# A change to a kernel

A Trainium2 kernel in Tile. Each change is traced through the code before it is run; then its result is given, and at the end why.

## The inputs

From the reference program:

~~~python
kernel_name = 'mk_seq_postln_d2_jaxref_r8_8b5587'
~~~

The reference program's inputs, by name, type and shape:

~~~text
L0_attn_x: float32 [16, 256, 128]
L0_attn_Wq: float32 [128, 128]
L0_attn_Wk: float32 [128, 128]
L0_attn_Wv: float32 [128, 128]
L0_attn_Eq: float32 [129, 8]
L0_attn_Ek: float32 [129, 8]
L0_attn_Ev: float32 [129, 8]
L0_ffn_Wqkv: float32 [6, 128, 3072]
L0_ffn_q_scale: float32 [6, 64]
L0_ffn_k_scale: float32 [6, 64]
L0_ffn_Wo: float32 [6, 1024, 128]
L0_ffn_ln_g: float32 [6, 128]
L0_ffn_ln_b: float32 [6, 128]
L0_ffn_W1: float32 [6, 128, 682]
L0_ffn_b1: float32 [6, 682]
L0_ffn_W2: float32 [6, 341, 128]
L0_ffn_b2: float32 [6, 128]
L1_attn_Wqkv: float32 [128, 384]
L1_attn_bqkv: float32 [384]
L1_attn_Wout: float32 [128, 128]
L1_attn_bout: float32 [128]
L1_ffn_gate_w: float32 [128, 8]
L1_ffn_w1: float32 [8, 128, 64]
L1_ffn_b1: float32 [8, 64]
L1_ffn_w2: float32 [8, 64, 128]
L1_ffn_b2: float32 [8, 128]
~~~

## The kernel

This version passes the check below. Parts that the changes do not touch are left out, as marked.

~~~python
import math
from contextlib import ExitStack
from types import SimpleNamespace
import numpy as np
import concourse.bass as bass
import concourse.tile as tile
from concourse import mybir
from concourse.masks import make_identity
from concourse._compat import with_exitstack
F32 = mybir.dt.float32
AF = mybir.ActivationFunctionType
ALU = mybir.AluOpType
AX = mybir.AxisListType
PSUM = bass.MemoryType.PSUM
DRAM = bass.MemoryType.DRAM
P = 128
NB, S, D = 16, 256, 128
NT = S // P
H, HD = 16, 8
MAXD = 64
NREL = 2 * MAXD + 1
NEXT = 2 * S - 1
NTAB = 2 * S - 16
DEPTH = 6
DH = 64
INNER = H * DH
DI = 341
WIN = 32
QK_SCALE = 8.0
NE, EC = 8, 64
LN_EPS = 1e-5
NEG = -1e30
def shape_constants():
    f = np.float32
    c = {}
    r = np.arange(NREL)[:, None]
    u = np.clip(np.arange(NEXT) - (S - 1), -MAXD, MAXD)[None, :] + MAXD
    c["c_asc"] = (r == u).astype(f)
    c["c_desc"] = np.ascontiguousarray(c["c_asc"][:, ::-1])
    sel = np.zeros((HD, 16, 16, HD), f)
# ... lines 41 to 44 left out
    ss = np.zeros((16, HD, 8, P), f)
    for j in range(16):
        for g in range(8):
            ss[j, :, g, 16 * g + j] = 1
    c["sumsel"] = ss.reshape(P, 8 * P)
    c["seld"] = np.tile(np.eye(HD, dtype=f), (16, 1))
    c["dmask"] = np.repeat(np.eye(16, dtype=f), HD, axis=0)
    c["anti"] = np.ascontiguousarray(np.eye(P, dtype=f)[::-1])
    half = np.arange(0, DH, 2, dtype=f)
    inv_freq = (f(1.0) / np.power(f(10000.0), half / f(DH))).astype(f)
    t = np.arange(S, dtype=f)
    fr = t[:, None] * inv_freq[None, :]
    fr = np.concatenate([fr, fr], -1)
    base = ((half + f(0.4 * DH)) / f(1.4 * DH)).astype(f)
    power = (t - f(S // 2)) / f(WIN // 2)
    scale = np.power(base[None, :], power[:, None]).astype(f)
    scale = np.concatenate([scale, scale], -1)
    inv = (f(1.0) / scale).astype(f)
    sign = np.where(np.arange(DH) < DH // 2, f(-1), f(1))[None, :]
    cos, sin = np.cos(fr).astype(f), np.sin(fr).astype(f) * sign
    rot = np.stack([cos * scale, sin * scale, cos * inv, sin * inv])
    c["rot"] = np.ascontiguousarray(
# ... lines 67 to 76 stand in the diff
    )
    es = np.zeros((NE, NE // 2, 2, EC), f)
    for e in range(NE):
        es[e, e // 2, e % 2, :] = 1
    c["esel"] = es.reshape(NE, (NE // 2) * 2 * EC)
    low = (np.arange(NE)[None, :] < np.arange(NE)[:, None]).astype(f)
    c["lower"] = np.ascontiguousarray(np.tile(low.reshape(1, -1), (P, 1)))
    return {k: np.ascontiguousarray(v, dtype=f) for k, v in c.items()}
def bcast(ap, shape):
    return ap.to_broadcast(list(shape))
@with_exitstack
def transformer_kernel(ctx: ExitStack, tc: tile.TileContext, I, out: bass.AP):
    nc = tc.nc
    V, A, G, T = nc.vector, nc.scalar, nc.gpsimd, nc.tensor
    const = ctx.enter_context(tc.tile_pool(name="const", bufs=1))
# ... lines 92 to 97 stand in the diff
        return p2.tile([P, 1024], F32, name="big")
    def small():
        return p1.tile([P, 512], F32, name="small")
    flip = [0]
    def evac(o, i):
        flip[0] += 1
        if flip[0] % 3:
            A.copy(o, i)
        else:
            V.tensor_copy(o, i)
    ident = const.tile([P, P], F32, name="ident")
    make_identity(nc, ident)
    mhalf = const.tile([P, 1], F32, name="mhalf")
    V.memset(mhalf, -0.5)
    xb = [xp.tile([P, NT, D], F32, name=f"xb{b}") for b in range(NB)]
    def inv_sqrt(o, i):
        G.tensor_tensor(o, i, bcast(mhalf, i.shape), ALU.pow)
    def layernorm(o, i):
        st = lnp.tile([P, 6], F32, name="ln_st")
        V.bn_stats(st, i)
        mv = lnp.tile([P, 2], F32, name="ln_mv")
        V.bn_aggr(mv, st)
        ve = lnp.tile([P, 1], F32, name="ln_ve")
        V.tensor_scalar_add(ve, mv[:, 1:2], LN_EPS)
        rs = lnp.tile([P, 1], F32, name="ln_rs")
        inv_sqrt(rs, ve)
# ... lines 124 to 132 stand in the diff
        w["w2"] = wp.tile([P, 3, D], F32, name="w_2")
        nc.gpsimd.dma_start(
            w["w2"][:, 0:2, :], I["L0_ffn_W2"][i, 0 : 2 * P].rearrange("(c p) f -> p c f", p=P)
        )
        nc.gpsimd.dma_start(w["w2"][0 : DI - 2 * P, 2, :], I["L0_ffn_W2"][i, 2 * P : DI])
        return w
    env = SimpleNamespace(
        big=big,
        small=small,
        evac=evac,
        ident=ident,
        inv_sqrt=inv_sqrt,
        layernorm=layernorm,
        load_layer=load_layer,
    )
    layer0 = relative_attention(tc, I, xb, env)
    with tc.tile_pool(name="xap", bufs=1) as xap:
        xa = [xap.tile([P, NT, D], F32, name=f"xa{b}") for b in range(NB)]
        local_layers(tc, I, xa, xb, layer0, env)
        causal_attention(tc, I, xa, xb, env)
        experts(tc, I, xa, out, env)
def relative_attention(tc, I, xb, env):
    nc = tc.nc
    V, A, G, T = nc.vector, nc.scalar, nc.gpsimd, nc.tensor
    big, small, evac, ident = env.big, env.small, env.evac, env.ident
    layernorm = env.layernorm
    scale = 1.0 / HD**0.5
    with ExitStack() as ctx:
        tab = ctx.enter_context(tc.tile_pool(name="r_tab", bufs=1))
        xin = ctx.enter_context(tc.tile_pool(name="r_xin", bufs=2))
# ... lines 163 to 167 left out
        wv = tab.tile([P, D], F32, name="r_wv")
        nc.sync.dma_start(wv, I["L0_attn_Wv"])
# ... lines 170 to 176 left out
        pp = tab.tile([P, NT, S], F32, name="r_pp")
        tv = tab.tile([P, 384, HD], F32, name="r_tv")
        with tc.tile_pool(name="r_setup", bufs=1) as su, tc.tile_pool(
            name="r_dram", bufs=1, space=DRAM
        ) as dr:
            for n, src in (("q", "L0_attn_Wq"), ("k", "L0_attn_Wk")):
                w = su.tile([P, D], F32, name=f"r_w{n}")
                nc.sync.dma_start(w, I[src])
                wrep[n] = tab.tile([P, H, 16, HD], F32, name=f"r_wrep{n}")
                V.tensor_copy(
                    wrep[n],
                    bcast(w.rearrange("p (h d) -> p h d", h=H).unsqueeze(2), (P, H, 16, HD)),
                )
                wpad[n] = tab.tile([P, 4, 4, 32], F32, name=f"r_wpad{n}")
                G.memset(wpad[n], 0.0)
                G.tensor_copy(
# ... lines 193 to 195 left out
            for n in ("Eq", "Ek"):
                lo = su.tile([P, HD], F32, name=f"r_{n}lo")
                hi = su.tile([1, HD], F32, name=f"r_{n}hi")
                nc.sync.dma_start(lo, I[f"L0_attn_{n}"][0:P])
                nc.sync.dma_start(hi, I[f"L0_attn_{n}"][P:NREL])
                em[n] = (lo, hi)
            for n in ("c_asc", "c_desc"):
                lo = su.tile([P, NEXT], F32, name=f"r_{n}lo")
                hi = su.tile([1, NEXT], F32, name=f"r_{n}hi")
                nc.sync.dma_start(lo, I[n][0:P])
                nc.sync.dma_start(hi, I[n][P:NREL])
                cc[n] = (lo, hi)
# ... lines 208 to 212 left out
            def toeplitz(dst, n, c):
# ... lines 214 to 227 left out
                V.tensor_copy(dst, ps[:, 0:NTAB])
# ... lines 229 to 233 left out
            for mc in range(NT):
                ps = small()
                for g in range(8):
                    o = 240 - P * mc - 16 * g
                    T.matmul(
                        ps[:, 0:S],
                        lhsT=sumsel[:, g, :],
                        rhs=prod[:, o : o + S],
# ... lines 242 to 244 left out
                V.tensor_copy(pp[:, mc, :], ps[:, 0:S])
# ... lines 246 to 249 left out
            first = S - 1 - MAXD
            last = NEXT - first - NREL
            nc.sync.dma_start(evx[0:first], bcast(ev[0:1], (first, HD)))
            nc.sync.dma_start(evx[first : first + NREL], ev)
            nc.sync.dma_start(evx[first + NREL : NEXT], bcast(ev[NREL - 1 : NREL], (last, HD)))
            win = su.tile([P, 384 * HD], F32, name="r_win")
            nc.sync.dma_start(
                win, bass.AP(evx.tensor, evx.offset, [[HD, P], [1, 384 * HD]])
            )
            tvf = tv.rearrange("p s d -> p (s d)")
            for i in range(384 * HD // 512):
                ps = small()
                T.matmul(
                    ps, lhsT=anti, rhs=win[:, i * 512 : (i + 1) * 512], start=True, stop=True
                )
                V.tensor_copy(tvf[:, i * 512 : (i + 1) * 512], ps)
        one = ctx.enter_context(tc.tile_pool(name="r_one", bufs=1))
        two = ctx.enter_context(tc.tile_pool(name="r_two", bufs=2))
        layer0 = None
        for b in range(NB):
# ... lines 270 to 319 left out
            for lc in range(NT):
# ... lines 321 to 338 left out
                for mc in range(NT):
                    for g0 in range(0, 8, 4):
                        ps = big().rearrange("p (g h j) -> p g h j", g=4, h=H)
                        for g in range(4):
                            lg = 8 * lc + g0 + g
# ... lines 344 to 352 left out
                        V.tensor_add(
# ... lines 354 to 357 left out
                            bcast(
                                pp[:, mc, ls : ls + 64]
                                .rearrange("p (g j) -> p g j", j=16)
                                .unsqueeze(2),
                                (P, 4, H, 16),
                            ),
                        )
                rq = one.tile([P, H, S], F32, name="r_rq")
                for g0 in range(0, 16, 4):
                    ps = big().rearrange("p (g h j) -> p g h j", g=4, h=H)
# ... lines 368 to 376 left out
                    A.copy(
# ... lines 378 to 380 left out
                pT = one.tile([P, NT, H, P], F32, name="r_pT")
                den = two.tile([P, H], F32, name="r_den")
                def logits(a):
                    hs = slice(4 * a, 4 * a + 4)
                    ps = big().rearrange("p (g s) -> p g s", g=4)
# ... lines 386 to 393 left out
                    lg = two.tile([P, 4, S], F32, name="r_lg")
                    V.tensor_add(lg, ps, rq[:, hs, :])
                    ps = big().rearrange("p (g s) -> p g s", g=4)
                    for g in range(4):
                        for mc in range(NT):
                            T.transpose(
                                ps[:, g, mc * P : (mc + 1) * P], rk[:, mc, 4 * a + g, :], ident
                            )
                    V.tensor_add(lg, ps, lg)
                    mx = two.tile([P, 4], F32, name="r_mx")
                    V.tensor_reduce(mx, lg, AX.X, ALU.max, negate=True)
                    nb = two.tile([P, 4], F32, name="r_nb")
                    V.tensor_scalar_mul(nb, mx, scale)
                    pr = two.tile([P, 4, S], F32, name="r_pr")
                    for g in range(4):
                        A.activation(
                            pr[:, g, :],
                            lg[:, g, :],
                            AF.Exp,
                            bias=nb[:, g : g + 1],
                            scale=scale,
                            accum_out=den[:, 4 * a + g : 4 * a + g + 1],
                        )
                    return pr
                prs = {}
                for a in range(5):
                    if a < 4:
                        prs[a] = logits(a)
                    if a:
                        for mc in range(NT):
                            ps = small().rearrange("p (g s) -> p g s", g=4)
                            for g in range(4):
                                T.transpose(
                                    ps[:, g, :], prs[a - 1][:, g, mc * P : (mc + 1) * P], ident
                                )
                            A.copy(pT[:, mc, 4 * a - 4 : 4 * a, :], ps)
                z = one.tile([P, H, P], F32, name="r_z")
                for g0 in range(0, 8, 4):
                    ps = big().rearrange("p (g h j) -> p g h j", g=4, h=H)
                    for g in range(4):
                        for mc in range(NT):
                            s0 = 16 * (8 * lc + g0 + g) - P * mc + P
                            T.matmul(
                                ps[:, g],
                                lhsT=tv[:, s0 : s0 + 16, :].rearrange("p s d -> p (s d)"),
                                rhs=pT[:, mc, :, 16 * (g0 + g) : 16 * (g0 + g + 1)],
# ... lines 440 to 442 left out
                    V.tensor_mul(
                        z[:, :, 16 * g0 : 16 * g0 + 64].rearrange("p h (g j) -> p g h j", j=16),
                        ps,
                        bcast(dmask.unsqueeze(1).unsqueeze(1), (P, 4, H, 16)),
                    )
                ps = small()
                for h in range(H):
                    o = ps[:, h * HD : (h + 1) * HD]
                    for mc in range(NT):
                        T.matmul(
                            o,
                            lhsT=pT[:, mc, h, :],
# ... lines 455 to 459 left out
                rd = two.tile([P, H], F32, name="r_rd")
                V.reciprocal(rd, den)
                y = two.tile([P, H, HD], F32, name="r_y")
                V.tensor_mul(
                    y,
                    ps[:, 0:D].rearrange("p (h d) -> p h d", h=H),
                    bcast(rd.unsqueeze(2), (P, H, HD)),
                )
                yf = y.rearrange("p h d -> p (h d)")
                V.tensor_add(yf, yf, x[:, lc, :])
                layernorm(xb[b][:, lc, :], yf)
        return layer0
def local_layers(tc, I, xa, xb, layer0, env):
    nc = tc.nc
    V, A, G, T = nc.vector, nc.scalar, nc.gpsimd, nc.tensor
    big, small, evac, ident = env.big, env.small, env.evac, env.ident
    HF = DH // 2
    NP = H // 2
    with ExitStack() as octx:
# ... lines 479 to 487 stand in the diff
            nc.sync.dma_start(
                sc[n].rearrange("p i d -> p (i d)"),
                I[f"L0_ffn_{n}_scale"].rearrange("i d -> (i d)").partition_broadcast(P),
            )
        b2 = cst.tile([P, DEPTH, D], F32, name="w_b2")
        nc.sync.dma_start(
            b2.rearrange("p i d -> p (i d)"),
            I["L0_ffn_b2"].rearrange("i d -> (i d)").partition_broadcast(P),
        )
        lng = cst.tile([P, DEPTH], F32, name="w_lng")
        lnb = cst.tile([P, DEPTH], F32, name="w_lnb")
        b1 = cst.tile([P, DEPTH, 2, 3], F32, name="w_b1")
        with nc.allow_non_contiguous_dma(reason="small vectors, one element per partition"):
            nc.sync.dma_start(lng, I["L0_ffn_ln_g"].rearrange("i p -> p i"))
            nc.sync.dma_start(lnb, I["L0_ffn_ln_b"].rearrange("i p -> p i"))
# ... lines 503 to 507 left out
                        b1[0:n, :, s, c], I["L0_ffn_b1"][:, o : o + n].rearrange("i p -> p i")
                    )
        mean = cst.tile([P, P], F32, name="w_mean")
        V.memset(mean, 1.0 / D)
        def shifted(pool, name, src, width):
            xs = pool.tile([P, width * S], F32, name=name)
            for k in range(width):
                ps = small()
                for t in range(NT):
                    T.transpose(ps[:, t * P : (t + 1) * P], src[k][:, t, :], ident)
                o = k * S
                A.copy(xs[0 : D // 2, o : o + S], ps[0 : D // 2, 0:S])
                V.tensor_copy(xs[D // 2 : D, o + 1 : o + S], ps[D // 2 : D, 0 : S - 1])
                G.memset(xs[D // 2 : D, o : o + 1], 0.0)
            return xs
# ... lines 523 to 535 stand in the diff
                    ta = one.tile([P, NT, DH], F32, name=f"a_ta{n}")
                    tb = one.tile([P, NT, DH], F32, name=f"a_tb{n}")
                    G.tensor_mul(ta, rot[:, at], bcast(s_.unsqueeze(1), (P, NT, DH)))
                    for lo, hi in ((0, HF), (HF, 0)):
                        G.tensor_mul(
                            tb[:, :, lo : lo + HF],
                            rot[:, at + 1, :, lo : lo + HF],
# ... lines 543 to 718 stand in the diff
                thr = ctx.enter_context(tc.tile_pool(name=f"f_thr{i}", bufs=3))
                NG = NB // 2
                W = 2 * S
                xn = [one.tile([P, W], F32, name=f"f_xn{g}") for g in range(NG)]
                for g in range(NG):
                    xs = shifted(two, "f_xs", xa[2 * g : 2 * g + 2], 2)
                    ps = small()
                    T.matmul(ps, lhsT=mean, rhs=xs, start=True, stop=True)
                    d = two.tile([P, W], F32, name="f_d")
                    V.tensor_sub(d, xs, ps)
                    sq = two.tile([P, W], F32, name="f_sq")
                    G.tensor_mul(sq, d, d)
                    ps = small()
                    T.matmul(ps, lhsT=mean, rhs=sq, start=True, stop=True)
                    ve = two.tile([P, W], F32, name="f_ve")
                    V.tensor_scalar_add(ve, ps, LN_EPS)
                    A.activation(ve, ve, AF.Sqrt)
                    V.reciprocal(ve, ve)
                    G.tensor_mul(d, d, ve)
                    V.tensor_scalar(
                        xn[g], d, lng[:, i : i + 1], lnb[:, i : i + 1], ALU.mult, ALU.add
                    )
                for g in range(NG):
                    hT = two.tile([P, 3, W], F32, name="f_hT")
                    for c in range(3):
# ... lines 744 to 752 left out
                        gl = thr.tile([P, W], F32, name="f_gl")
                        A.activation(gl[0:n], pg[0:n], AF.Gelu, bias=b1[0:n, i, 1, c : c + 1])
# ... lines 755 to 762 left out
                        V.scalar_tensor_tensor(
# ... lines 764 to 767 left out
                            ALU.add,
                            ALU.mult,
                        )
                    for k in range(2 * NT):
                        x = xa[2 * g + k // NT][:, k % NT, :]
# ... lines 773 to 782 left out
                        xw = thr.tile([P, D], F32, name="f_xw")
                        G.tensor_add(xw, x, b2[:, i, :])
                        V.tensor_add(x, ps[:, 0:D], xw)
def causal_attention(tc, I, xa, xb, env):
    nc = tc.nc
    V, A, G, T = nc.vector, nc.scalar, nc.gpsimd, nc.tensor
    big, small, evac, ident = env.big, env.small, env.evac, env.ident
    layernorm = env.layernorm
    scale = 1.0 / math.sqrt(HD)
    with ExitStack() as ctx:
        cst = ctx.enter_context(tc.tile_pool(name="c_cst", bufs=1))
        two = ctx.enter_context(tc.tile_pool(name="c_two", bufs=2))
        thr = ctx.enter_context(tc.tile_pool(name="c_thr", bufs=4))
        wqkv = cst.tile([P, 3 * D], F32, name="c_wqkv")
        nc.sync.dma_start(wqkv, I["L1_attn_Wqkv"])
        wout = cst.tile([P, D], F32, name="c_wout")
        nc.sync.dma_start(wout, I["L1_attn_Wout"])
        mask = cst.tile([P, NT, S], F32, name="c_mask")
        nc.sync.dma_start(mask, I["causal"].rearrange("p (t s) -> p t s", t=NT))
        bv = cst.tile([P, D], F32, name="c_bv")
        nc.sync.dma_start(bv, I["L1_attn_bqkv"][2 * D : 3 * D].partition_broadcast(P))
        bo = cst.tile([P, D], F32, name="c_bo")
        nc.sync.dma_start(bo, I["L1_attn_bout"].partition_broadcast(P))
        wpad, bias = {}, {}
        for n, at in (("q", 0), ("k", D)):
            wpad[n] = cst.tile([P, 4, 4, 32], F32, name=f"c_wpad{n}")
            G.memset(wpad[n], 0.0)
            G.tensor_copy(
                wpad[n][:, :, :, 0:HD],
                wqkv[:, at : at + D].rearrange("p (a g d) -> p g a d", a=4, g=4),
            )
            bias[n] = cst.tile([P, 4], F32, name=f"c_b{n}")
            V.memset(bias[n], 0.0)
            with nc.allow_non_contiguous_dma(reason="small vectors, one element per partition"):
                for a in range(4):
                    o = at + 32 * a
                    nc.sync.dma_start(
                        bias[n][32 * a : 32 * a + HD, :],
                        I["L1_attn_bqkv"][o : o + 32].rearrange("(g d) -> d g", g=4),
                    )
        V.tensor_scalar_mul(bias["k"], bias["k"], scale)
        def project(b):
            for t in range(NT):
                y = two.tile([P, D], F32, name="c_y0")
                G.tensor_add(y, xb[b][:, t, :], xa[b][:, t, :])
                layernorm(xb[b][:, t, :], y)
            ps = small()
            for t in range(NT):
                T.transpose(ps[:, t * P : (t + 1) * P], xb[b][:, t, :], ident)
            xT = two.tile([P, S], F32, name="c_xT")
            A.copy(xT, ps[:, 0:S])
            qk = {}
            for n in ("q", "k"):
                ps = big().rearrange("p (g s) -> p g s", g=4)
                for g in range(4):
                    T.matmul(
                        ps[:, g, :],
                        lhsT=wpad[n][:, g].rearrange("p a d -> p (a d)"),
                        rhs=xT,
                        start=True,
                        stop=True,
                    )
                qk[n] = two.tile([P, 4, S], F32, name=f"c_{n}P")
                bb = bcast(bias[n].unsqueeze(2), (P, 4, S))
                V.scalar_tensor_tensor(
                    qk[n], ps, 1.0 if n == "q" else scale, bb, ALU.mult, ALU.add
                )
            ps = small()
            for t in range(NT):
                T.matmul(
                    ps[:, t * P : (t + 1) * P],
                    lhsT=xT[:, t * P : (t + 1) * P],
                    rhs=wqkv[:, 2 * D : 3 * D],
                    start=True,
                    stop=True,
                )
            v = two.tile([P, NT, D], F32, name="c_v")
            V.tensor_add(
                v,
                ps[:, 0 : NT * D].rearrange("p (t f) -> p t f", t=NT),
                bcast(bv.unsqueeze(1), (P, NT, D)),
            )
            return qk, v
        def weights(qk, lc, a, den):
            ps = big().rearrange("p (g s) -> p g s", g=4)
            for g in range(4):
                T.matmul(
                    ps[:, g, :],
                    lhsT=qk["q"][32 * a : 32 * a + HD, g, lc * P : (lc + 1) * P],
                    rhs=qk["k"][32 * a : 32 * a + HD, g, :],
                    start=True,
                    stop=True,
                )
            lg = thr.tile([P, 4, S], F32, name="c_lg")
            V.tensor_add(lg, ps, bcast(mask[:, lc].unsqueeze(1), (P, 4, S)))
            nb = thr.tile([P, 4], F32, name="c_nb")
            V.tensor_reduce(nb, lg, AX.X, ALU.max, negate=True)
            for g in range(4):
                A.activation(
                    lg[:, g, :],
                    lg[:, g, :],
                    AF.Exp,
                    bias=nb[:, g : g + 1],
                    accum_out=den[:, 4 * a + g : 4 * a + g + 1],
                )
            return lg
# ... lines 889 to 894 left out
        def finish(b, lc, v, pT, den):
# ... lines 896 to 905 left out
            rd = two.tile([P, H], F32, name="c_rd")
# ... lines 907 to 915 left out
            oT = two.tile([P, P], F32, name="c_oT")
# ... lines 917 to 925 left out
        def catch_up(n):
            while len(behind) > n:
                b, lc, a, v, lg, pT, den = behind.pop(0)
# ... lines 929 to 932 left out
        for b in range(NB):
            qk, v = ready
            for lc in range(NT):
                pT = two.tile([P, NT, H, P], F32, name="c_pT")
                den = two.tile([P, H], F32, name="c_den")
# ... lines 938 to 943 left out
def experts(tc, I, xa, out, env):
    nc = tc.nc
    V, A, G, T = nc.vector, nc.scalar, nc.gpsimd, nc.tensor
    big, small, evac, ident = env.big, env.small, env.evac, env.ident
# ... lines 948 to 950 left out
    NK = 2 * NT
    W = 2 * S
    with ExitStack() as ctx:
        cst = ctx.enter_context(tc.tile_pool(name="e_cst", bufs=1))
        two = ctx.enter_context(tc.tile_pool(name="e_two", bufs=2))
        thr = ctx.enter_context(tc.tile_pool(name="e_thr", bufs=3))
# ... lines 957 to 972 left out
        for g in range(NG):
# ... lines 974 to 991 left out
            mx = two.tile([P, NK], F32, name="e_mx")
# ... lines 993 to 1084 left out
~~~

## The check

Each version is built for the chip and then run in the instruction-level simulator with its race detector on. The run must end, and the outputs must be finite and agree with the reference within bounds. A version can fail by a data race, a semaphore race, a deadlock, NaN or inf, wrong values, a read of memory that it has not written, or a refusal by the build. The simulator fills memory that was never written with NaN and refuses most reads of bytes that still belong to an earlier tile. Tile gives a tile its slot at its first write; tiles of one tag take their slots in the order in which the code first writes them, while other ready work may be reordered; a deadlock over slots is found when the kernel is built.

## Change 1, to the kernel above

~~~diff
--- before.py
+++ after.py
@@ -67,10 +67,10 @@
         rot.reshape(4, NT, P, DH).transpose(2, 0, 1, 3).reshape(P, 4 * NT * DH)
     ).astype(f)
     i = np.arange(P)[:, None]
-    j = np.arange(P)[None, :]
-    c["band0"] = np.where((j <= i) & (j >= i - WIN), f(0), f(NEG))
-    j = np.arange(P + WIN)[None, :]
-    c["band1"] = np.where((j >= i) & (j <= i + WIN), f(0), f(NEG))
+    j = np.arange(2 * WIN)[None, :]
+    seen = (j >= i % WIN) & (j <= i % WIN + WIN)
+    c["band1"] = np.where(seen, f(0), f(NEG))
+    c["band0"] = np.where(seen & ((i >= WIN) | (j >= WIN)), f(0), f(NEG))
     causal = np.where(np.arange(S)[None, :] <= np.arange(S)[:, None], f(0), f(-10000.0))
     c["causal"] = np.ascontiguousarray(
         causal.reshape(NT, P, S).transpose(1, 0, 2).reshape(P, NT * S)
@@ -92,6 +92,7 @@
     xp = ctx.enter_context(tc.tile_pool(name="xp", bufs=1))
     lnp = ctx.enter_context(tc.tile_pool(name="lnp", bufs=4))
     wp = ctx.enter_context(tc.tile_pool(name="wp", bufs=2))
+    wq = ctx.enter_context(tc.tile_pool(name="wq", bufs=1))
     p2 = ctx.enter_context(tc.tile_pool(name="p2", bufs=2, space=PSUM))
     p1 = ctx.enter_context(tc.tile_pool(name="p1", bufs=4, space=PSUM))
     def big():
@@ -124,9 +125,9 @@
         V.tensor_scalar(o, i, mv[:, 0:1], rs, ALU.subtract, ALU.mult)
     def load_layer(i):
         w = {}
-        w["qkv"] = wp.tile([P, 3 * INNER], F32, name="w_qkv")
+        w["qkv"] = wq.tile([P, 3 * INNER], F32, name="w_qkv")
         nc.sync.dma_start(w["qkv"], I["L0_ffn_Wqkv"][i])
-        w["o"] = wp.tile([P, INNER // P, D], F32, name="w_o")
+        w["o"] = wq.tile([P, INNER // P, D], F32, name="w_o")
         nc.gpsimd.dma_start(w["o"], I["L0_ffn_Wo"][i].rearrange("(c p) f -> p c f", p=P))
         w["w1"] = wp.tile([P, 2 * DI], F32, name="w_1")
         nc.sync.dma_start(w["w1"], I["L0_ffn_W1"][i])
@@ -479,9 +480,10 @@
         cst = octx.enter_context(tc.tile_pool(name="w_cst", bufs=1))
         rot = cst.tile([P, 4, NT, DH], F32, name="w_rot")
         nc.sync.dma_start(rot, I["rot"].rearrange("p (a t d) -> p a t d", a=4, t=NT))
-        band = [cst.tile([P, P + WIN * t], F32, name=f"w_band{t}") for t in range(NT)]
+        band = [cst.tile([P, 2 * WIN], F32, name=f"w_band{t}") for t in range(NT)]
         for t in range(NT):
             nc.sync.dma_start(band[t], I[f"band{t}"])
+        V.tensor_scalar_mul(rot[:, 0:2], rot[:, 0:2], QK_SCALE)
         sc = {}
         for n in ("q", "k"):
             sc[n] = cst.tile([P, DEPTH, DH], F32, name=f"w_{n}s")
@@ -523,13 +525,21 @@
         w_next = layer0
         for i in range(DEPTH):
             w = w_next
-            if i + 1 < DEPTH:
-                w_next = env.load_layer(i + 1)
             src = xb if i == 0 else xa
             with ExitStack() as ctx:
                 one = ctx.enter_context(tc.tile_pool(name=f"a_one{i}", bufs=1))
                 two = ctx.enter_context(tc.tile_pool(name=f"a_two{i}", bufs=2))
                 thr = ctx.enter_context(tc.tile_pool(name=f"a_thr{i}", bufs=3))
+                vp = ctx.enter_context(tc.tile_pool(name=f"a_vp{i}", bufs=4))
+                A.add_instruction(
+                    mybir.InstLoadActFuncSet(
+                        name=nc.get_next_instruction_name(),
+                        engine=mybir.EngineType.Activation,
+                        ins=[],
+                        outs=[],
+                        act_func_set_id=6,
+                    )
+                )
                 tabs = {}
                 for n, at in (("q", 0), ("k", 2)):
                     s_ = sc[n][:, i, :]
@@ -543,176 +553,224 @@
                             bcast(s_[:, hi : hi + HF].unsqueeze(1), (P, NT, HF)),
                         )
                     tabs[n] = (ta, tb)
-                def project(b, res):
-                    xs = shifted(two, "a_xs", [src[b]], 1)
-                    qkT = {n: two.tile([P, NP, S], F32, name=f"a_{n}T") for n in ("q", "k")}
-                    res["qkT"], res["v"] = qkT, []
-                    for t in range(NT):
-                        lhs = xs[:, t * P : (t + 1) * P]
-                        for n, at in (("q", 0), ("k", INNER)):
-                            ta, tb = tabs[n]
-                            u = two.tile([P, H, DH], F32, name="a_u")
-                            r = two.tile([P, H, DH], F32, name="a_r")
-                            sq = one.tile([P, H, DH], F32, name="a_sq")
-                            for c in range(2):
-                                ps = small()
+                xs_of, kT_of = {}, {}
+                st = [dict() for _ in range(NB * NT)]
+                def inv_sqrt(o, i):
+                    G.tensor_scalar_max(i, i, 1e-24)
+                    y = two.tile([P, 2, H], F32, name="a_y")
+                    A.activation(y, i, AF.Ln)
+                    A.activation(y, y, AF.Exp, scale=-0.5)
+                    G.tensor_mul(i, i, y)
+                    G.tensor_mul(i, i, y)
+                    G.tensor_scalar(i, i, -0.5, 1.5, ALU.mult, ALU.add)
+                    G.tensor_mul(o, i, y)
+                def inputs(n):
+                    b, t = divmod(n, NT)
+                    if t == 0:
+                        xs = two.tile([P, NT, P + DH], F32, name="a_xs")
+                        ps = small()
+                        for k in range(NT):
+                            T.transpose(ps[:, k * P : (k + 1) * P], src[b][:, k, :], ident)
+                        lo, hi = slice(0, D // 2), slice(D // 2, D)
+                        A.copy(
+                            xs[lo, :, 0:P], ps[lo, 0:S].rearrange("p (t s) -> p t s", t=NT)
+                        )
+                        V.tensor_copy(xs[hi, 0, 1:P], ps[hi, 0 : P - 1])
+                        V.tensor_copy(xs[hi, 1, 0:P], ps[hi, P - 1 : S - 1])
+                        G.memset(xs[hi, 0, 0:1], 0.0)
+                        G.tensor_copy(xs[:, :, P : P + DH], xs[:, :, 0:DH])
+                        xs_of[b] = xs
+                def project_qk(n):
+                    b, t = divmod(n, NT)
+                    lhs = xs_of[b][:, t, 0:P]
+                    ss = two.tile([P, 2, H], F32, name="a_ss")
+                    us = []
+                    for j, (m, at) in enumerate((("q", 0), ("k", INNER))):
+                        ta, tb = tabs[m]
+                        ps = big()
+                        for c in range(2):
+                            T.matmul(
+                                ps[:, c * 512 : (c + 1) * 512],
+                                lhsT=lhs,
+                                rhs=w["qkv"][:, at + c * 512 : at + (c + 1) * 512],
+                                start=True,
+                                stop=True,
+                            )
+                        ps3 = ps.rearrange("p (h d) -> p h d", h=H)
+                        u = two.tile([P, H, DH], F32, name=f"a_u{m}")
+                        r = two.tile([P, H, DH], F32, name="a_r")
+                        sq = one.tile([P, H, DH], F32, name="a_sq")
+                        A.activation(sq, ps3, AF.Square)
+                        V.tensor_mul(u, ps3, bcast(ta[:, t].unsqueeze(1), (P, H, DH)))
+                        swapped = bass.AP(
+                            ps.tensor, ps.offset + HF, [list(ps.ap[0]), [DH, H], [-HF, 2], [1, HF]]
+                        )
+                        V.tensor_mul(
+                            r.rearrange("p h (s e) -> p h s e", s=2),
+                            swapped,
+                            bcast(
+                                tb[:, t].rearrange("p (s e) -> p s e", s=2).unsqueeze(1),
+                                (P, H, 2, HF),
+                            ),
+                        )
+                        V.tensor_reduce(ss[:, j], sq, AX.X, ALU.add)
+                        us.append((u, r))
+                    rn = two.tile([P, 2, H], F32, name="a_rn")
+                    inv_sqrt(rn, ss)
+                    for j in range(2):
+                        u, r = us[j]
+                        G.tensor_add(u, u, r)
+                        G.tensor_mul(u, u, bcast(rn[:, j].unsqueeze(2), (P, H, DH)))
+                    st[n]["u"] = [u.rearrange("p h d -> p (h d)") for u, _ in us]
+                def project_v(n):
+                    b, t = divmod(n, NT)
+                    xs = xs_of[b]
+                    va = vp.tile([P, 2, NP, DH], F32, name="a_va")
+                    vb = vp.tile([P, 2, NP, DH], F32, name="a_vb")
+                    wv = w["qkv"][:, 2 * INNER :].rearrange("p (c e d) -> p c e d", c=NP, e=2)
+                    for e in range(2):
+                        ps = small()
+                        T.matmul(
+                            ps,
+                            lhsT=xs[:, t, DH * e : DH * e + P],
+                            rhs=wv[:, :, e, :],
+                            start=True,
+                            stop=True,
+                        )
+                        A.copy(va[:, e].rearrange("p c d -> p (c d)"), ps)
+                    if t == 0:
+                        G.memset(vb[0:WIN, 0], 0.0)
+                        G.memset(vb[DH : DH + WIN, 1], 0.0)
+                    else:
+                        before = st[n - 1]["va"]
+                        nc.sync.dma_start(vb[0:WIN, 0], before[P - WIN : P, 0])
+                        nc.sync.dma_start(vb[DH : DH + WIN, 1], before[WIN:DH, 1])
+                    nc.sync.dma_start(vb[WIN:P, 0], va[0 : P - WIN, 0])
+                    nc.sync.dma_start(vb[0:WIN, 1], va[P - WIN : P, 1])
+                    nc.sync.dma_start(vb[WIN:DH, 1], va[0:WIN, 1])
+                    nc.sync.dma_start(vb[DH + WIN : P, 1], va[DH : DH + WIN, 1])
+                    st[n]["va"], st[n]["vb"] = va, vb
+                def turn_qk(n):
+                    b, t = divmod(n, NT)
+                    if t == 0:
+                        kT_of[b] = two.tile([P, NP, WIN + S], F32, name="a_kT")
+                        G.memset(kT_of[b][:, :, 0:WIN], 0.0)
+                    qT = thr.tile([P, NP, P], F32, name="a_qT")
+                    kT = kT_of[b][:, :, WIN + t * P : WIN + (t + 1) * P]
+                    for j, dst in enumerate((qT, kT)):
+                        for c in range(2):
+                            ps = small().rearrange("p (c s) -> p c s", c=4)
+                            for m in range(4):
+                                o = (4 * c + m) * P
+                                T.transpose(ps[:, m, :], st[n]["u"][j][:, o : o + P], ident)
+                            if j == 1 and c == 1:
+                                V.tensor_copy(dst[:, 4 * c : 4 * c + 4], ps)
+                            else:
+                                A.copy(dst[:, 4 * c : 4 * c + 4], ps)
+                    st[n]["qT"] = qT
+                def weights(n):
+                    b, t = divmod(n, NT)
+                    qT, kT = st[n]["qT"], kT_of[b]
+                    ps = big().rearrange("p (s c k) -> p s c k", s=2, c=NP)
+                    for c in range(NP):
+                        for win in range(4):
+                            for e in range(2):
+                                q0 = WIN * win
                                 T.matmul(
-                                    ps,
-                                    lhsT=lhs,
-                                    rhs=w["qkv"][:, at + c * 512 : at + (c + 1) * 512],
+                                    ps[q0 : q0 + WIN, (e + win // 2) % 2, c, :],
+                                    lhsT=qT[DH * e : DH * (e + 1), c, q0 : q0 + WIN],
+                                    rhs=kT[
+                                        DH * e : DH * (e + 1), c, t * P + q0 : t * P + q0 + 2 * WIN
+                                    ],
                                     start=True,
                                     stop=True,
                                 )
-                                hs = slice(c * NP, (c + 1) * NP)
-                                ps3 = ps.rearrange("p (h d) -> p h d", h=NP)
-                                A.activation(sq[:, hs], ps3, AF.Square)
-                                V.tensor_mul(
-                                    u[:, hs], ps3, bcast(ta[:, t].unsqueeze(1), (P, NP, DH))
-                                )
-                                for lo, hi in ((0, HF), (HF, 0)):
-                                    V.tensor_mul(
-                                        r[:, hs, lo : lo + HF],
-                                        ps3[:, :, hi : hi + HF],
-                                        bcast(
-                                            tb[:, t, lo : lo + HF].unsqueeze(1), (P, NP, HF)
-                                        ),
+                    lg = two.tile([P, NP, 2, DH], F32, name="a_lg")
+                    V.tensor_add(
+                        lg,
+                        ps.rearrange("p s c k -> p c s k"),
+                        bcast(band[t].unsqueeze(1).unsqueeze(1), (P, NP, 2, DH)),
+                    )
+                    lg = lg.rearrange("p c s k -> p (c s) k")
+                    nb = two.tile([P, H], F32, name="a_nb")
+                    V.tensor_reduce(nb, lg, AX.X, ALU.max, negate=True)
+                    pr = thr.tile([P, H, DH], F32, name="a_pr")
+                    den = two.tile([P, H], F32, name="a_den")
+                    for h in range(H):
+                        A.activation(
+                            pr[:, h],
+                            lg[:, h],
+                            AF.Exp,
+                            bias=nb[:, h : h + 1],
+                            accum_out=den[:, h : h + 1],
+                        )
+                    rd = two.tile([P, H], F32, name="a_rd")
+                    V.reciprocal(rd, den)
+                    G.tensor_mul(pr, pr, bcast(rd.unsqueeze(2), (P, H, DH)))
+                    st[n]["pr"] = pr.rearrange("p (c s) k -> p c (s k)", c=NP)
+                def turn_weights(n):
+                    pT = two.tile([P, NP, P], F32, name="a_pT")
+                    for c in range(2):
+                        ps = small().rearrange("p (c s) -> p c s", c=4)
+                        for m in range(4):
+                            T.transpose(ps[:, m, :], st[n]["pr"][:, 4 * c + m, :], ident)
+                        A.copy(pT[:, 4 * c : 4 * c + 4], ps)
+                    st[n]["pT"] = pT
+                def values(n):
+                    pT = st[n]["pT"]
+                    oT = two.tile([P, NP, P], F32, name="a_oT")
+                    for half in range(2):
+                        po = small().rearrange("p (c s) -> p c s", c=4)
+                        for c in range(4 * half, 4 * half + 4):
+                            for win in range(4):
+                                for e in range(2):
+                                    r0 = DH * ((e + win // 2) % 2)
+                                    vx = st[n]["va" if win % 2 else "vb"]
+                                    q0 = WIN * win
+                                    T.matmul(
+                                        po[DH * e : DH * (e + 1), c % 4, q0 : q0 + WIN],
+                                        lhsT=vx[r0 : r0 + DH, e, c, :],
+                                        rhs=pT[r0 : r0 + DH, c, q0 : q0 + WIN],
+                                        start=True,
+                                        stop=True,
                                     )
-                            ss = two.tile([P, H], F32, name="a_ss")
-                            V.tensor_reduce(ss, sq, AX.X, ALU.add)
-                            V.tensor_scalar_max(ss, ss, 1e-24)
-                            rn = two.tile([P, H], F32, name="a_rn")
-                            env.inv_sqrt(rn, ss)
-                            G.tensor_add(u, u, r)
-                            G.tensor_mul(u, u, bcast(rn.unsqueeze(2), (P, H, DH)))
-                            res[n, t] = u.rearrange("p h d -> p (h d)")
-                            yield
-                        v = two.tile([P, INNER], F32, name=f"a_v{t}")
-                        for c in range(2):
-                            ps = small()
-                            T.matmul(
-                                ps,
-                                lhsT=lhs,
-                                rhs=w["qkv"][:, 2 * INNER + c * 512 : 2 * INNER + (c + 1) * 512],
-                                start=True,
-                                stop=True,
-                            )
-                            A.copy(v[:, c * 512 : (c + 1) * 512], ps)
-                        res["v"].append(v)
-                        if t == 0:
-                            vw = two.tile([WIN, INNER], F32, name="a_vw")
-                            nc.sync.dma_start(vw, v[P - WIN : P, :])
-                            res["vw"] = vw
-                        for n in ("q", "k"):
-                            for c in range(2):
-                                ps = small().rearrange("p (c s) -> p c s", c=4)
-                                for j in range(4):
-                                    o = (4 * c + j) * P
-                                    T.transpose(ps[:, j, :], res[n, t][:, o : o + P], ident)
-                                evac(
-                                    qkT[n][:, 4 * c : 4 * c + 4, t * P : (t + 1) * P], ps
-                                )
-                        yield
-                def heads_of(g):
-                    return [4 * g + 2 * (s % 2) + s // 2 for s in range(4)]
-                def weights(t, g, res):
-                    K0 = t * P - WIN * t
-                    KW = P + WIN * t
-                    qkT = res["qkT"]
-                    ps = big().rearrange("p (g s) -> p g s", g=4)
-                    for s, h in enumerate(heads_of(g)):
-                        r0 = DH * (h % 2)
+                        A.copy(oT[:, 4 * half : 4 * half + 4], po)
+                    st[n]["oT"] = oT
+                def output(n):
+                    b, t = divmod(n, NT)
+                    ps = small()
+                    for c in range(NP):
                         T.matmul(
-                            ps[:, s, 0:KW],
-                            lhsT=qkT["q"][r0 : r0 + DH, h // 2, t * P : (t + 1) * P],
-                            rhs=qkT["k"][r0 : r0 + DH, h // 2, K0 : K0 + KW],
-                            start=True,
-                            stop=True,
-                        )
-                    lg = thr.tile([P, 4, P + WIN], F32, name="a_lg")
-                    V.tensor_add(
-                        lg[:, :, 0:KW], ps[:, :, 0:KW], bcast(band[t].unsqueeze(1), (P, 4, KW))
-                    )
-                    mx = thr.tile([P, 4], F32, name="a_mx")
-                    V.tensor_reduce(mx, lg[:, :, 0:KW], AX.X, ALU.max, negate=True)
-                    nb = thr.tile([P, 4], F32, name="a_nb")
-                    V.tensor_scalar_mul(nb, mx, QK_SCALE)
-                    den = thr.tile([P, 4], F32, name="a_den")
-                    for s in range(4):
-                        A.activation(
-                            lg[:, s, 0:KW],
-                            lg[:, s, 0:KW],
-                            AF.Exp,
-                            bias=nb[:, s : s + 1],
-                            scale=QK_SCALE,
-                            accum_out=den[:, s : s + 1],
-                        )
-                    rd = thr.tile([P, 4], F32, name="a_rd")
-                    V.reciprocal(rd, den)
-                    G.tensor_mul(
-                        lg[:, :, 0:KW], lg[:, :, 0:KW], bcast(rd.unsqueeze(2), (P, 4, KW))
-                    )
-                    return lg
-                def values(t, g, lg, oT, res):
-                    ps = small().rearrange("p (g s) -> p g s", g=4)
-                    for s in range(4):
-                        T.transpose(ps[:, s, :], lg[:, s, WIN * t : WIN * t + P], ident)
-                    pT = thr.tile([P, 4, P], F32, name="a_pT")
-                    evac(pT, ps)
-                    if t:
-                        ps = small().rearrange("p (g s) -> p g s", g=4)
-                        for s in range(4):
-                            T.transpose(ps[0:WIN, s, :], lg[:, s, 0:WIN], ident)
-                        pW = thr.tile([WIN, 4, P], F32, name="a_pW")
-                        evac(pW, ps[0:WIN])
-                    po = small().rearrange("p (c s) -> p c s", c=4)
-                    for s, h in enumerate(heads_of(g)):
-                        r0 = DH * (h % 2)
-                        o = po[r0 : r0 + DH, h // 2 - 2 * g, :]
-                        cols = slice(h * DH, (h + 1) * DH)
-                        T.matmul(
-                            o, lhsT=res["v"][t][:, cols], rhs=pT[:, s, :], start=True, stop=not t
-                        )
-                        if t:
-                            T.matmul(
-                                o, lhsT=res["vw"][:, cols], rhs=pW[:, s, :], start=False, stop=True
-                            )
-                    evac(oT[:, 2 * g : 2 * g + 2, :], po[:, 0:2, :])
-                def attend(b, res):
-                    steps = [(t, g) for t in range(NT) for g in range(4)]
-                    late = None
-                    for at in steps + [None]:
-                        if at is not None:
-                            t, g = at
-                            if g == 0:
-                                oTs = two.tile([P, NP, P], F32, name="a_oT")
-                            now = (t, g, weights(t, g, res), oTs)
-                        if late is not None:
-                            t, g, lg, oT = late
-                            values(t, g, lg, oT, res)
-                            if g == 3:
-                                ps = small()
-                                for c in range(NP):
-                                    T.matmul(
-                                        ps[:, 0:D],
-                                        lhsT=oT[:, c, :],
-                                        rhs=w["o"][:, c, :],
-                                        start=(c == 0),
-                                        stop=(c == NP - 1),
-                                    )
-                                V.tensor_add(xa[b][:, t, :], ps[:, 0:D], src[b][:, t, :])
-                        late = now if at is not None else None
-                        yield
-                res = {}
-                for _ in project(0, res):
-                    pass
-                for b in range(NB):
-                    nxt = {}
-                    ahead = project(b + 1, nxt) if b + 1 < NB else iter(())
-                    for _ in attend(b, res):
-                        next(ahead, None)
-                    for _ in ahead:
-                        pass
-                    res = nxt
+                            ps[:, 0:D],
+                            lhsT=st[n]["oT"][:, c, :],
+                            rhs=w["o"][:, c, :],
+                            start=(c == 0),
+                            stop=(c == NP - 1),
+                        )
+                    V.tensor_add(xa[b][:, t, :], ps[:, 0:D], src[b][:, t, :])
+                    if n:
+                        st[n - 1].clear()
+                N = NB * NT
+                inputs(0)
+                for at in range(N + 3):
+                    if at >= 3:
+                        turn_weights(at - 3)
+                    if at < N:
+                        project_qk(at)
+                    if 1 <= at <= N:
+                        turn_qk(at - 1)
+                    if at < N:
+                        project_v(at)
+                    if at >= 3:
+                        values(at - 3)
+                    if 2 <= at <= N + 1:
+                        weights(at - 2)
+                    if at >= 3:
+                        output(at - 3)
+                    if at + 1 < N:
+                        inputs(at + 1)
+            if i + 1 < DEPTH:
+                w_next = env.load_layer(i + 1)
             with ExitStack() as ctx:
                 one = ctx.enter_context(tc.tile_pool(name=f"f_one{i}", bufs=1))
                 two = ctx.enter_context(tc.tile_pool(name=f"f_two{i}", bufs=2))
~~~

### Trace

1. Hunks in order.
- Constants: `band0`, `band1` become [128, 64] masks by `i % WIN`.
- New SBUF pool `wq`, bufs=1; `w_qkv` and `w_o` move into it.
- `band` tiles become [P, 64]; `rot[:, 0:2]` is scaled by 8.
- `load_layer(i + 1)` moves behind the attention block; pool `vp` (bufs=4); a hand-placed table load, set id 6.
- The attention body becomes stages `inputs`, `project_qk`, `project_v`, `turn_qk`, `weights`, `turn_weights`, `values`, `output`, run for `at` in 0..34. Tags `a_xs`, `a_uq`, `a_uk`, `a_r`, `a_va`, `a_vb`, `a_kT`, `a_qT`, `a_pr`, `a_pT`; PSUM `big` (2 slots of 2 banks) and `small` (4 slots of 1 bank).

2. Pool `wq`. Layer i+1's `w_qkv` and `w_o` wait on layer i's last readers, `project_v(31)` and `output(31)`. Both are traced before the load and depend on nothing after it. `w_1` and `w_2` keep two slots while the feed-forward block reads layer i. No cycle arises.

3. Slots, by first write and last read.
- `a_r` (2): both allocated in one `project_qk`, read at its end.
- `a_sq` (1): the q tile is reduced before k's Square.
- `a_uq`/`a_uk` (2): written at `at`=n, read at n+1.
- `a_qT` (3): written n+1, read n+2.
- `a_kT` (2): written at 2b+1 and 2b+2, last read at 2b+3, where batch b+1 takes the other slot.
- `a_pr` (3): written n+2, read n+3.
- `a_va`/`a_vb` (4): at `at`=3, `project_v(3)` comes before `values(0)`, so tiles 0..3 are live, exactly 4. At `at`=4, tile 0's last reader `values(0)` is already traced.
- `output(n)` clears `st[n-1]` at n+3, after its last use at n+2.
Every tag fits its pool.

4. Space per partition. `wq`: 12+4 = 16 KiB, against 32 before. `wp` about 8.5, `xb` 16, `xa` 16. `w_cst` about 9. `one` 6. `two`: uq, uk, r, lg, pT, oT at 8 each = 48, kT 8·288·4·2 = 18, xs 3. `thr`: 24. `vp`: 2·4·4 = 32. The sum is about 198 KiB with small tiles, roughly 10 below the usable 208.

5. Who writes `xs`? Low partitions: both tiles, columns 0:128. High partitions: tile 0 columns 1:128 from `ps[hi, 0:127]`, column 0 by memset, tile 1 from `ps[hi, 127:255]`. This equals the old shift. Columns 128:192 copy 0:64, so `xs[:, t, 64:192]` is tokens rotated by 64, all written.

6. `vb` coverage. `va[p,0]` is token p; `va[p,1]` is token (p+64)%128. `vb[:,0]` is tokens −32..95. `vb[0:32,1]` = va[96:128,1] = tokens 32..63; `vb[32:64,1]` = tokens 64..95; `vb[64:96,1]` = `before[32:64,1]` = previous 96..127; `vb[96:128,1]` = tokens 0..31. All 128 rows are written. In `values`: win 0 needs −32..31; e=0 reads vb[0:64,0], e=1 reads vb[64:128,1], both right. Win 1 needs 0..63: va[0:64,0] and va[64:128,1]. Win 2 needs 32..95: vb[64:128,0] and vb[0:64,1]. Win 3 needs 64..127: va[64:128,0] and va[0:64,1]. The indices agree.

7. Masks and scale. Key column j of window `win` is token q0−32+j, and the query is q0+i%32. `j >= i%32` gives key ≥ query−32, and `j <= i%32+32` gives key ≤ query. `band0` removes j<32 for rows under 32, the zero padding of `kT`. The factor 8 enters only q's tables; `ss` comes from unrotated `ps3`, so Exp without `scale` is equal to the old form.

8. `swapped`. Dim 0 is kept; steps 64, −32, 1 from offset 32 read half 1 then half 0 of each head, elements 0..1023, inside `big`. It is the only PSUM tensor input, `tb` being in SBUF.

9. `inv_sqrt`. y = exp(−0.5 ln x), then y·(1.5 − 0.5·x·y²), one Newton step; x ≥ 1e-24 keeps it finite. All GpSimd operands are SBUF. The Trainium skill does not say which set has id 6; its page "ScalarE: Activation LUTs" states that a compiler pass places a load before each activation needing one. No fault is shown by the printed lines here.

10. `weights`: do two row tiles share a bank? `ps` is `p (s c k)`, so s=0 is columns 0:512 (first bank) and s=1 the second. Operands start at partition 64e, so e is the row tile. With c=0: (win0,e0) bank 0, partitions 0:32; (0,1) bank 1, 0:32; (1,0) bank 0, 32:64; (1,1) bank 1; (2,0) bank 1, 64:96; (2,1) bank 0, 64:96. In any bank × quadrant, win fixes the quadrant and s then fixes e, so one row tile owns it for every c. Each matmul has `start=True` and accumulates nothing. By bank × quadrant this closes; by whole bank, rows 0 and 64 both write bank 0.

11. `values`: the same question. `po` is one bank. The row tile is `r0 = DH * ((e + win // 2) % 2)`; the output is partitions 64e:64e+64. With c=0: (0,0) row 0, partitions 0:64; (0,1) row 64, 64:128; (1,0) row 0, 0:64; (1,1) row 64, 64:128; (2,0) row 64, partitions 0:64; (2,1) row 0, 64:128; then (3,0), (3,1) alike. Partitions 0:64 get row 0 at (1,0) and row 64 at (2,0), two instructions apart; partitions 64:128 get row 64 at (1,1) and row 0 at (2,1). At the step to c=1 the rows flip back. Same bank, same quadrants, different row tiles, differing only in columns.

12. Is anything between them? The loop holds only matmuls, and (0,0) already waits for the `pT` chunk and for the DMA into `vb[WIN:P, 0]` that (2,0) reads, so no operand wait falls between (1,0) and (2,0). The Trainium skill, "PSUM — Partial Sum Buffer", states that two TensorE writes from different row tiles of one tiling mode into one bank × quadrant collide, at four or more columns with the error, and software must synchronise them; here there are 32 columns. Matmuls start and end in program order, yet different row tiles overlap in time. Tile gives two TensorE instructions queue order only, which does not cover this case. The removed `values` had all operands starting at partition 0, and the removed `heads_of` order sent each head parity to its own bank of `big`. The conflict stands, first at `values(0)`, `at`=3, layer 0.

13. Remaining. `oT` is fully written: `po` covers 4 chunks × 4 windows × both halves. `output` is one accumulation group in its own bank.

14. Weighing. Slots, space, coverage and arithmetic close. The unordered writes of step 11 appear on every schedule. A build refusal of the table load or the negative step is possible but not shown. The run is expected to stop on a PSUM bank conflict in `values`; a pass would need the builder to order those matmuls.

Verdict before the run: it fails with a data race (chance of passing: 33 in 100).

### Result

The version failed with a data race.

~~~text
PsumBankConflict: PSUM bank conflict (core 0): PE WRITE(small_11461) and the earlier PE WRITE(small_11461) both use PSUM bank 5, partitions 0-31, and nothing orders them: the earlier instruction is PE instruction #6883 and engine PE is only synchronized with PE instructions through #6874. PSUM collision: two Tensor Engine matmuls from different row tiles (stationary operands at SBUF partitions 0 and 64, tiling mode 64x64) write the same PSUM bank quadrant (partitions 0-63 and 0-63) without ordering. The PE array runs different row tiles of one tiling mode concurrently; on trn2 this is NRT error 1004 (PSUM_COLLISION) at 4 or more fp32 columns per matmul and silently wrong sums at 1-2 columns.
Prior Instruction I-11464 :  PE Matmult out=[dt.float32@small_11461_set+32:[[512, 64], [1, 32]]] in=[dt.float32@a_pT_11372_set+32:[[1024, 64], [1, 32]], dt.float32@a_va_11111_set:[[1024, 64], [1, 64]]] start_tensor_calc=True stop_tensor_calc=True tile_size=(64, 64) tile_position=(0, 0) 
Current Instruction I-11466 :  PE Matmult out=[dt.float32@small_11461_set+64:[[512, 64], [1, 32]]] in=[dt.float32@a_pT_11372_set+65600:[[1024, 64], [1, 32]], dt.float32@a_vb_11112_set+65536:[[1024, 64], [1, 64]]] start_tensor_calc=True stop_tensor_calc=True tile_size=(64, 64) tile_position=(64, 0) 
~~~

## Trying a fix

Step 11 found it. I-11464 is (win 1, e 0), row tile 0, at `small_11461_set+32`; I-11466 is (win 2, e 0), row tile 64, at `+64`; both use bank 5. The repair here gives each half, `win // 2`, its own bank.

~~~diff
--- before.py
+++ after.py
@@ -720,20 +720,20 @@
                     pT = st[n]["pT"]
                     oT = two.tile([P, NP, P], F32, name="a_oT")
-                    for half in range(2):
-                        po = small().rearrange("p (c s) -> p c s", c=4)
-                        for c in range(4 * half, 4 * half + 4):
-                            for win in range(4):
-                                for e in range(2):
-                                    r0 = DH * ((e + win // 2) % 2)
-                                    vx = st[n]["va" if win % 2 else "vb"]
-                                    q0 = WIN * win
-                                    T.matmul(
-                                        po[DH * e : DH * (e + 1), c % 4, q0 : q0 + WIN],
-                                        lhsT=vx[r0 : r0 + DH, e, c, :],
-                                        rhs=pT[r0 : r0 + DH, c, q0 : q0 + WIN],
-                                        start=True,
-                                        stop=True,
-                                    )
-                        A.copy(oT[:, 4 * half : 4 * half + 4], po)
+                    po = big().rearrange("p (w c s) -> p w c s", w=2, c=NP)
+                    for c in range(NP):
+                        for win in range(4):
+                            for e in range(2):
+                                r0 = DH * ((e + win // 2) % 2)
+                                vx = st[n]["va" if win % 2 else "vb"]
+                                q0 = WIN * win
+                                o0 = WIN * (win % 2)
+                                T.matmul(
+                                    po[DH * e : DH * (e + 1), win // 2, c, o0 : o0 + WIN],
+                                    lhsT=vx[r0 : r0 + DH, e, c, :],
+                                    rhs=pT[r0 : r0 + DH, c, q0 : q0 + WIN],
+                                    start=True,
+                                    stop=True,
+                                )
+                    A.copy(oT.rearrange("p c (w s) -> p w c s", w=2), po)
                     st[n]["oT"] = oT
                 def output(n):
~~~

Index w picks a 512-column bank of `big`. Within one bank, e fixes both the quadrants and the row tile, so no quadrant sees two row tiles. All 1024 columns are written before the copy, which restores the order of `oT`. PSUM space is unchanged, but `big` now serves four tiles per step from two slots; each waits only on earlier readers, so no cycle arises. A fault later in the run, hidden until now, remains the main risk. Chance of passing: 85 in 100.

The patched version passed the check.

The run confirms that the reported collision is gone and that the check finds no second fault behind it; the patched version was not run on a chip. The patch cures the fault by layout and adds no wait between matmuls. It gives up two things: `values` now shares the two `big` slots with `project_qk` and `weights`, and the single `A.copy` can no longer empty one half while matmuls fill the other.

## Why change 1 failed

The rule comes from the message and from the Trainium skill, "PSUM — Partial Sum Buffer": row tiles of one tiling mode may not write one bank × quadrant unordered. Before the change, operands starting at partition 0 protected `values`. After the patch, both row tiles still share a bank on different quadrants, as in `weights`. The vendor guide quoted on that page bars different row tiles from the whole bank, so a chip may ask for more.

The trace in hindsight. Step 11 decided it, with the pair "two instructions apart", and step 12 supplied the rule. The build accepted the table load and the negative step of `swapped`, the doubts of step 14. The patched version keeps `weights`, so the whole-bank doubt of step 10 is closed for the simulator only. Step 12's "first at `values(0)`" is likely; the message names no iteration. Step 9 left set id 6 open, step 2 rested on left-out readers of `w_1` and `w_2`, and step 7 compared the placing of the factor 8 with the old code only.

To carry over. When matmuls with operands starting at different SBUF partitions (here 0 and 64) are packed into one PSUM tile, list bank, quadrant and row tile for each loop index. Check that no bank × quadrant is written from two row tiles of one tiling mode without a wait or an explicit drain between them, even at disjoint columns.
